# Value path of the attention block: padded value latents, direct PSUM-to-V3 copy, fewer replication DMAs, and a new order for value spreading and hidden-layer work on Pool and ScalarE

A Trainium2 kernel in raw Bass, reviewed for correctness before it was run.

## The reference

~~~python
import numpy as np
import jax
import jax.numpy as jnp
def _softmax(x, axis=-1):
    return jax.nn.softmax(x, axis=axis)
def _gelu(x):
    return jax.nn.gelu(x, approximate=True)
def _silu(x):
    return jax.nn.silu(x)
def _sigmoid(x):
    return jax.nn.sigmoid(x)
def _layernorm(x, axis=-1, eps=1e-05):
    m = jnp.mean(x, axis=axis, keepdims=True)
    v = jnp.var(x, axis=axis, keepdims=True)
    return (x - m) / jnp.sqrt(v + eps)
def _scatter_add(tgt, idx, src, axis=0):
    return tgt.at[idx].add(src)
def _segment_sum(src, seg, n):
    return jax.ops.segment_sum(src, seg, n)
kernel_name = 'mk_vit_tower_cls_d1_tok_img1024_r4_e984e3'
def setup_inputs(seed: int=0):
    np.random.seed(seed)
    _w = jnp.asarray
    def _rec_inputs():
        import jax
        import jax.numpy as jnp
        _rk = jax.random.key(seed)
        x = -0.00016672 + 0.999947 * jax.random.normal(jax.random.fold_in(_rk, 1), (32, 3, 96, 96), jnp.float32)
        cls_tok = 0.02 * jax.random.normal(jax.random.fold_in(_rk, 5), (1, 1, 256), jnp.float32)
        return (x, cls_tok)
    x, cls_tok = _rec_inputs()
    def _L0_tok_setup():
        import jax, jax.numpy as jnp
        import numpy as np
        P = 16
        def _patchify(x):
            B, C, H, W = x.shape
            gh, gw = (H // P, W // P)
            x = x.reshape(B, C, gh, P, gw, P)
            x = x.transpose(0, 2, 4, 1, 3, 5)
            return x.reshape(B, gh * gw, C * P * P)
        key = jax.random.key(seed)
        k1, k2, k3, k4, k5 = jax.random.split(key, 5)
        B, C, S = (64, 3, 96)
        lin_in, lout = (P * P * C, 256)
        n_patches = (S // P) ** 2
        return {'x': jax.random.normal(k1, (B, C, S, S), dtype=jnp.float32), 'W': jax.random.normal(k2, (lout, lin_in), dtype=jnp.float32) * 0.02, 'b': jax.random.normal(k3, (lout,), dtype=jnp.float32) * 0.02, 'class_token': jax.random.normal(k4, (1, 1, lout), dtype=jnp.float32) * 0.02, 'pos_embedding': jax.random.normal(k5, (1, n_patches + 1, lout), dtype=jnp.float32) * 0.02}
    _L0_tok_all = _L0_tok_setup()
    _L0_tok_in = {k: v for k, v in _L0_tok_all.items() if k in ('W', 'b', 'class_token', 'pos_embedding')}
    del _L0_tok_all
    def _L0_attn_setup():
        import jax, jax.numpy as jnp
        import numpy as np
        B, T, C = (2, 512, 256)
        LAT = 64
        N_HEAD = 16
        HEAD_DIM = C // N_HEAD
        SCALE = 1.0 / np.sqrt(HEAD_DIM).astype(np.float32)
        key = jax.random.key(seed)
        ks = jax.random.split(key, 9)
        s_in = 0.02
        return {'x': jax.random.normal(ks[0], (B, T, C), dtype=jnp.float32), 'wq_lat': jax.random.normal(ks[1], (C, LAT), dtype=jnp.float32) * s_in, 'wk_lat': jax.random.normal(ks[2], (C, LAT), dtype=jnp.float32) * s_in, 'wv_lat': jax.random.normal(ks[3], (C, LAT), dtype=jnp.float32) * s_in, 'wq_heads': jax.random.normal(ks[4], (LAT, C), dtype=jnp.float32) * s_in, 'wk_heads': jax.random.normal(ks[5], (LAT, C), dtype=jnp.float32) * s_in, 'wv_heads': jax.random.normal(ks[6], (LAT, C), dtype=jnp.float32) * s_in, 'w_proj': jax.random.normal(ks[7], (C, C), dtype=jnp.float32) * s_in, 'b_proj': jnp.zeros((C,), dtype=jnp.float32)}
    _L0_attn_all = _L0_attn_setup()
    _L0_attn_in = {k: v for k, v in _L0_attn_all.items() if k in ('wq_lat', 'wk_lat', 'wv_lat', 'wq_heads', 'wk_heads', 'wv_heads', 'w_proj', 'b_proj')}
    del _L0_attn_all
    def _L0_ffn_setup():
        import jax, jax.numpy as jnp
        import numpy as np
        D_MODEL = 256
        M = 64
        INNER = 16
        key = jax.random.key(seed)
        ks = jax.random.split(key, 9)
        def init(k, shape, fan_in):
            bound = 1.0 / np.sqrt(fan_in)
            return jax.random.uniform(k, shape, jnp.float32, -bound, bound)
        x = jax.random.normal(ks[0], (16, 1024, D_MODEL), dtype=jnp.float32)
        Win = init(ks[1], (D_MODEL, M), D_MODEL)
        bin_ = init(ks[2], (M,), D_MODEL)
        W1 = init(ks[3], (M, INNER), 1)
        b1 = init(ks[4], (M, INNER), 1)
        W2 = init(ks[5], (M, INNER), INNER)
        b2 = init(ks[6], (M,), INNER)
        Wout = init(ks[7], (M, D_MODEL), M)
        bout = init(ks[8], (D_MODEL,), M)
        return {'x': x, 'Win': Win, 'bin_': bin_, 'W1': W1, 'b1': b1, 'W2': W2, 'b2': b2, 'Wout': Wout, 'bout': bout}
    _L0_ffn_all = _L0_ffn_setup()
    _L0_ffn_in = {k: v for k, v in _L0_ffn_all.items() if k in ('Win', 'bin_', 'W1', 'b1', 'W2', 'b2', 'Wout', 'bout')}
    del _L0_ffn_all
    return {'x': x, 'cls_tok': cls_tok, 'L0_tok_W': _L0_tok_in['W'], 'L0_tok_b': _L0_tok_in['b'], 'L0_tok_class_token': _L0_tok_in['class_token'], 'L0_tok_pos_embedding': _L0_tok_in['pos_embedding'], 'L0_attn_wq_lat': _L0_attn_in['wq_lat'], 'L0_attn_wk_lat': _L0_attn_in['wk_lat'], 'L0_attn_wv_lat': _L0_attn_in['wv_lat'], 'L0_attn_wq_heads': _L0_attn_in['wq_heads'], 'L0_attn_wk_heads': _L0_attn_in['wk_heads'], 'L0_attn_wv_heads': _L0_attn_in['wv_heads'], 'L0_attn_w_proj': _L0_attn_in['w_proj'], 'L0_attn_b_proj': _L0_attn_in['b_proj'], 'L0_ffn_Win': _L0_ffn_in['Win'], 'L0_ffn_bin_': _L0_ffn_in['bin_'], 'L0_ffn_W1': _L0_ffn_in['W1'], 'L0_ffn_b1': _L0_ffn_in['b1'], 'L0_ffn_W2': _L0_ffn_in['W2'], 'L0_ffn_b2': _L0_ffn_in['b2'], 'L0_ffn_Wout': _L0_ffn_in['Wout'], 'L0_ffn_bout': _L0_ffn_in['bout']}
def reference(x, cls_tok, L0_tok_W, L0_tok_b, L0_tok_class_token, L0_tok_pos_embedding, L0_attn_wq_lat, L0_attn_wk_lat, L0_attn_wv_lat, L0_attn_wq_heads, L0_attn_wk_heads, L0_attn_wv_heads, L0_attn_w_proj, L0_attn_b_proj, L0_ffn_Win, L0_ffn_bin_, L0_ffn_W1, L0_ffn_b1, L0_ffn_W2, L0_ffn_b2, L0_ffn_Wout, L0_ffn_bout):
    import jax
    import jax.numpy as jnp
    def _L0_tok_ref(x, W, b, class_token, pos_embedding):
        import jax, jax.numpy as jnp
        import numpy as np
        P = 16
        def _patchify(x):
            B, C, H, W = x.shape
            gh, gw = (H // P, W // P)
            x = x.reshape(B, C, gh, P, gw, P)
            x = x.transpose(0, 2, 4, 1, 3, 5)
            return x.reshape(B, gh * gw, C * P * P)
        patches = _patchify(x)
        proj = jnp.einsum('bnk,dk->bnd', patches, W) + b
        B = x.shape[0]
        cls = jnp.broadcast_to(class_token, (B, 1, proj.shape[-1]))
        out = jnp.concatenate([cls, proj], axis=1) + pos_embedding
        return out
    def _L0_attn_ref(x, wq_lat, wk_lat, wv_lat, wq_heads, wk_heads, wv_heads, w_proj, b_proj):
        import jax, jax.numpy as jnp
        import numpy as np
        B, T, C = (2, 512, 256)
        LAT = 64
        N_HEAD = 16
        HEAD_DIM = C // N_HEAD
        SCALE = 1.0 / np.sqrt(HEAD_DIM).astype(np.float32)
        Bx, Tx, Cx = x.shape
        q = x @ wq_lat @ wq_heads
        k = x @ wk_lat @ wk_heads
        v = x @ wv_lat @ wv_heads
        q = q.reshape(Bx, Tx, N_HEAD, HEAD_DIM).transpose(0, 2, 1, 3)
        k = k.reshape(Bx, Tx, N_HEAD, HEAD_DIM).transpose(0, 2, 1, 3)
        v = v.reshape(Bx, Tx, N_HEAD, HEAD_DIM).transpose(0, 2, 1, 3)
        att = jnp.einsum('bhqd,bhkd->bhqk', q, k) * SCALE
        causal = jnp.tril(jnp.ones((Tx, Tx), dtype=bool))
        att = jnp.where(causal[None, None], att, -jnp.inf)
        att = jax.nn.softmax(att, axis=-1)
        y = jnp.einsum('bhqk,bhkd->bhqd', att, v)
        y = y.transpose(0, 2, 1, 3).reshape(Bx, Tx, Cx)
        return y @ w_proj + b_proj
    def _L0_ffn_ref(x, Win, bin_, W1, b1, W2, b2, Wout, bout):
        import jax, jax.numpy as jnp
        import numpy as np
        D_MODEL = 256
        M = 64
        INNER = 16
        s = jnp.einsum('btd,dm->btm', x, Win) + bin_
        h = jax.nn.relu(s[..., None] * W1 + b1)
        g = jnp.einsum('btmh,mh->btm', h, W2) + b2
        out = jnp.einsum('btm,md->btd', g, Wout) + bout
        return out
    h = _L0_tok_ref(x, L0_tok_W, L0_tok_b, L0_tok_class_token, L0_tok_pos_embedding)
    h = jnp.concatenate([jnp.broadcast_to(cls_tok, (h.shape[0], 1, h.shape[2])), h], axis=1)
    h = h + _L0_attn_ref(_layernorm(h, axis=-1), L0_attn_wq_lat, L0_attn_wk_lat, L0_attn_wv_lat, L0_attn_wq_heads, L0_attn_wk_heads, L0_attn_wv_heads, L0_attn_w_proj, L0_attn_b_proj)
    h = h + _L0_ffn_ref(_layernorm(h, axis=-1), L0_ffn_Win, L0_ffn_bin_, L0_ffn_W1, L0_ffn_b1, L0_ffn_W2, L0_ffn_b2, L0_ffn_Wout, L0_ffn_bout)
    return h
_drawn_inputs = setup_inputs
def setup_inputs(seed=0):
    import zlib
    import numpy as np
    out = dict(_drawn_inputs(seed))
    spreads = {'L0_attn_b_proj': (0.0, 0.304)}
    factors = {'cls_tok': 5.909,
     'L0_tok_class_token': 8.0,
     'L0_attn_wq_lat': 8.0,
     'L0_attn_wk_lat': 8.0,
     'L0_attn_wv_lat': 6.569,
     'L0_attn_wq_heads': 8.0,
     'L0_attn_wk_heads': 8.0,
     'L0_attn_wv_heads': 6.323,
     'L0_attn_w_proj': 6.434,
     'L0_ffn_bin_': 55.723,
     'L0_ffn_Win': 3.293,
     'L0_ffn_W1': 3.224,
     'L0_ffn_bout': 3.228}
    for name, (base, spread) in spreads.items():
        noise = np.random.default_rng([zlib.crc32(name.encode()), seed]).standard_normal(out[name].shape)
        drawn = base * np.exp(spread * noise) if base else spread * noise
        out[name] = jnp.asarray(drawn.astype(out[name].dtype))
    for name, factor in factors.items():
        out[name] = (out[name] * factor).astype(out[name].dtype)
    return out
~~~

## The kernel before

This version passed the check below.

Parts that the change does not touch are left out, as marked.

~~~python
from contextlib import ExitStack
import concourse.bass as bass
from concourse import mybir
F32 = mybir.dt.float32
BF16 = mybir.dt.bfloat16
ALU = mybir.AluOpType
ACT = mybir.ActivationFunctionType
AX_X = mybir.AxisListType.X
IMAGES = 32
PATCH = 16
GRID = 6
NP = GRID * GRID
T = NP + 2
D = 256
DC = D // 128
KIN = 3 * PATCH * PATCH
KC = KIN // 128
LAT = 64
HEADS = 16
HD = D // HEADS
STRIPS = HEADS // 2
ROWS = 4
M = 64
INNER = 16
KH = INNER // 2
QB = 4
NQ = IMAGES // QB
QT = QB * T
WARM = 9
HALF = QT // 2
S3 = 3
CH = [(0, 3), (3, 3), (6, 2)]
VW = HD + 1
EPS = 1e-5
SCALE = float(HD) ** -0.5
SMALL = {"ident": 128, "causal": T, "parity": 2, "side": 2, "block": STRIPS, "tok_bias": DC, "cls2": 2 * DC,
         "pos0": DC, "pos": DC * NP, "bproj": DC, "bout": DC, "fbin": 1, "fw1": KH, "fb1": KH, "fw2": KH, "fb2": 1}
ATT_W = {"wlat": DC * 3 * LAT, "wqk_heads": D, "wv_heads": D}
FFN_W = {"wproj": DC * D, "win": DC * 2 * M, "wout": D}
# ... lines 40 to 43 left out
def build(nc, xT, wT, small_in, att_w_in, ffn_w_in, out):
    with ExitStack() as ctx:
        def sb(name, shape, dt=F32):
            return ctx.enter_context(nc.sbuf_tensor(name, shape, dt))
        def ps(name, shape):
            return ctx.enter_context(nc.psum_tensor(name, shape, F32))
        def sem(name):
            return ctx.enter_context(nc.semaphore(name))
# ... lines 52 to 58 left out
        side = small[:, columns(SMALL, "side")]
        block = small[0:S3 * T, columns(SMALL, "block")]
        tok_bias = small[:, columns(SMALL, "tok_bias")]
        cls2 = small[:, columns(SMALL, "cls2")].rearrange("p (c n) -> p c n", c=DC)
# ... lines 63 to 67 left out
        fw1, fb1 = small[:, columns(SMALL, "fw1")], small[:, columns(SMALL, "fb1")]
        fw2, fb2 = small[:, columns(SMALL, "fw2")], small[:, columns(SMALL, "fb2")]
        wlat = att_w[:, columns(ATT_W, "wlat")].rearrange("p (c n) -> p c n", c=DC)
        wqk_heads = att_w[:, columns(ATT_W, "wqk_heads")]
        wvh = att_w[0:LAT, columns(ATT_W, "wv_heads")]
        wproj = ffn_w[:, columns(FFN_W, "wproj")].rearrange("p (c n) -> p c n", c=DC)
        win = ffn_w[:, columns(FFN_W, "win")].rearrange("p (c n) -> p c n", c=DC)
        wout = ffn_w[:, columns(FFN_W, "wout")]
        ident_bf = sb("ident_bf", [HALF, HALF], BF16)
        causal_bf = sb("causal_bf", [HALF, QB * 2, T], BF16)
        posb = sb("posb", [128, DC, NP])
        minus_half = sb("minus_half", [HALF, 2])
        warm = sb("warm", [1, 1])
        warm_in = sb("warm_in", [128, 512], BF16)
        x_sb = sb("x_sb", [128, KC, QB * NP])
        x1_sb = sb("x1_sb", [128, KC, QB * NP])
        hT = sb("hT", [128, DC, QB, T])
        h_bias = sb("h_bias", [128, NQ, DC, QT])
        st1 = sb("st1", [HALF, 2, 6])
        mv1 = sb("mv1", [HALF, 2, 2])
        ve1 = sb("ve1", [HALF, 2])
        rstd1 = sb("rstd1", [HALF, 2])
        xn = sb("xn", [HALF, 2, D])
        xnT = sb("xnT", [128, DC, QT])
        lat_qk = sb("lat_qk", [128, QT])
        lat_v = sb("lat_v", [LAT, QT])
        Qm = sb("Qm", [128, DC, QB, 2, T])
        Kz = sb("Kz", [128, DC, QB, 2, T])
        V = sb("V", [HALF, 2, D])
        V3 = sb("V3", [S3 * T, 2, 2, D])
        Vbd = sb("Vbd", [S3 * T, QB, STRIPS, 2, VW])
        smax = sb("smax", [HALF, ROWS, QB * 2])
        P = sb("P", [HALF, QB, STRIPS, T])
        PT = sb("PT", [S3 * T, QB, len(CH), 2 * T])
        rsum = sb("rsum", [64 + T, 2, STRIPS * 2])
        y = sb("y", [64 + T, 2, D])
        yT = sb("yT", [128, DC, QB, T])
        h2T = sb("h2T", [128, DC, QT])
        h2T_last = sb("h2T_last", [128, DC, QT])
        h2_bias = sb("h2_bias", [128, NQ, DC, QT])
        st2 = sb("st2", [HALF, 2, 6])
        mv2 = sb("mv2", [HALF, 2, 2])
        ve2 = sb("ve2", [HALF, 2])
        rstd2 = sb("rstd2", [HALF, 2])
        xn2 = sb("xn2", [HALF, 2, D])
        xn2T = sb("xn2T", [128, DC, QT])
        s = sb("s", [128, QT])
        hid = sb("hid", [128, KH, QT])
        hidw = sb("hidw", [128, KH + 1, QT])
        hid_last = sb("hid_last", [128, KH, QT])
        hidw_last = sb("hidw_last", [128, KH + 1, QT])
        g = sb("g", [128, QT])
        g_last = sb("g_last", [128, QT])
        o = sb("o", [128, DC, QT])
        o_last = sb("o_last", [128, DC, QT])
        bank = ps("bank", [128, 8, 512])
        def halves_in(n, width=QT):
            return bank[:, n, 0:DC * width].rearrange("p (c n) -> p c n", c=DC)
        def tiles_in(n):
            return bank[0:HALF, n, :].rearrange("p (t d) -> p t d", t=2)
        def PT_in(n):
            return bank[0:S3 * T, n, 0:2 * len(CH) * 2 * T].rearrange("p (b j n) -> p b j n", b=2, j=len(CH))
        def s_in(n):
            return bank[:, n, 0:QT]
        hT1_ps, hT2_ps, h1_ps = halves_in(5, QB * NP), halves_in(0, QB * NP), tiles_in(1)
        scores = bank[0:HALF, 0:ROWS, 0:QB * 2 * T].rearrange("p r (n k) -> p r n k", k=T)
        hT_ps = halves_in(4, QB * NP)
        PT_ps = [PT_in(0), PT_in(1)]
        xn2T_ps = halves_in(5)
        h_ps = tiles_in(2)
        y_ps = [bank[0:64 + T, 4 + t, 0:STRIPS * 2 * VW].rearrange("p (s a v) -> p s a v", s=STRIPS, a=2)
                for t in range(2)]
        s_ps = s_in(3)
        v_ps = tiles_in(6)
        yT_ps = [bank[:, u, 0:DC * 2 * T].rearrange("p (c t n) -> p c t n", c=DC, t=2) for u in range(2)]
        xnT_ps = halves_in(3)
        q_ps, k_ps = halves_in(4), halves_in(5)
        o_ps = halves_in(2)
        proj_ps = halves_in(6)
        lqk_ps = bank[:, 7, 0:QT]
        lv_ps = bank[0:LAT, 7, QT:2 * QT]
        h2_ps = tiles_in(5)
        w_tok_in = [sem("w_tok0_in"), sem("w_tok1_in")]
        small_in_sem, att_w_sem, ffn_w_sem = sem("small_in_sem"), sem("att_w_sem"), sem("ffn_w_sem")
        warm_set, warm_done = sem("warm_set"), sem("warm_done")
        x_in, x1_in = sem("x_in"), sem("x1_in")
        psum_clear, set_dve, set_pool = sem("psum_clear"), sem("set_dve"), sem("set_pool")
        hT_done, hT_kept = sem("hT_done"), sem("hT_kept")
        h_done = sem("h_done")
        st1_done, mv1_done, ve1_done, rstd1_done, xn_made = (
            sem("st1_done"), sem("mv1_done"), sem("ve1_done"), sem("rstd1_done"), sem("xn_made"))
        xnT_done, xnT_kept = sem("xnT_done"), sem("xnT_kept")
        lat_done, lat_kept = sem("lat_done"), sem("lat_kept")
        V_done, V_copied, V3_in, V_kept = sem("V_done"), sem("V_copied"), sem("V3_in"), sem("V_kept")
        V3_COUNT = 16 * S3 * 2
        Q_done, Q_kept = sem("Q_done"), sem("Q_kept")
        K_done, K_kept = sem("K_done"), sem("K_kept")
        S_done, max_done, sub_done, exp_done = sem("S_done"), sem("max_done"), sem("sub_done"), sem("exp_done")
        PT_done, PT_kept = sem("PT_done"), sem("PT_kept")
        y_done, rsum_done, y_made = sem("y_done"), sem("rsum_done"), sem("y_made")
        yT_done, yT_kept = sem("yT_done"), sem("yT_kept")
        proj_done, h2T_made, h2_done = sem("proj_done"), sem("h2T_made"), sem("h2_done")
        h_bias_made, h2_bias_made = sem("h_bias_made"), sem("h2_bias_made")
        st2_done, mv2_done, ve2_done, rstd2_done, xn2_made = (
            sem("st2_done"), sem("mv2_done"), sem("ve2_done"), sem("rstd2_done"), sem("xn2_made"))
        xn2T_done, xn2T_kept = sem("xn2T_done"), sem("xn2T_kept")
        s_done, s_kept = sem("s_done"), sem("s_kept")
        hid_made = sem("hid_made")
        affine_made = sem("affine_made")
        folded = sem("folded")
        hidw_dve_made = sem("hidw_dve_made")
        hidw_made, g_made = sem("hidw_made"), sem("g_made")
        o_done, o_made, o_out = sem("o_done"), sem("o_made"), sem("o_out")
        x_v = xT.rearrange("q p n -> q p n")
        SET_H = 1 + DC + 2
        SET_DVE = SET_H + 4
        blk = ctx.enter_context(nc.Block())
        def again(n):
            return not isinstance(n, int) or n >= 1
        def steps(eng, step):
            step(0, lambda n: 0 <= n < NQ)
            step(1, lambda n: 0 <= n < NQ)
            with eng.Fori(2, NQ - 2) as q:
                step(q, lambda n: True)
        LAST4, LAST3, LAST2, LAST = NQ - 4, NQ - 3, NQ - 2, NQ - 1
        ACT_PARTS = 2 * (LAST3 + 1) + 2
        @blk.sync
        def _(sp):
            sp.dma_start(x_sb[:].rearrange("p k n -> p (k n)"), x_v[0]).then_inc(x_in, 16)
            sp.dma_start(small[:], small_in).then_inc(small_in_sem, 16)
            sp.dma_start(x1_sb[:].rearrange("p k n -> p (k n)"), x_v[1]).then_inc(x1_in, 16)
            sp.dma_start(ffn_w[:], ffn_w_in).then_inc(ffn_w_sem, 16)
            sp.sem_inc(o_out, 16)
            def load(q):
                if isinstance(q, int) and q == 2:
                    sp.wait_ge(hT_done, 2)
                else:
                    sp.wait_ge(hT_done, 2 * q)
                sp.dma_start(x_sb[:].rearrange("p k n -> p (k n)"),
                             x_v[bass.ds(q, 1)].rearrange("a p n -> (a p) n")).then_inc(x_in, 16)
            def store(q, src=o):
                sp.wait_ge(o_made, q + 1)
                sp.dma_start(out[bass.ds(q, 1)].rearrange("a p n -> (a p) n"),
                             src[:].rearrange("p c n -> p (c n)")).then_inc(o_out, 16)
            def replicate_v(q):
                sp.wait_ge(V_copied, q + 1)
                for third in range(S3):
                    for u in range(2):
                        sp.dma_start(V3[third * T:(third + 1) * T, :, u, :], V[u * T:(u + 1) * T, :, :]).then_inc(V3_in, 16)
            def step(q, have):
                if not isinstance(q, int) or q > 0:
                    load(q + 2)
                replicate_v(q + 1)
                if have(q - 2):
                    store(q - 2)
            load(2)
            replicate_v(0)
            steps(sp, step)
            replicate_v(LAST)
            for q in (LAST4, LAST3, LAST2):
                store(q)
            store(LAST, src=o_last)
            sp.wait_ge(o_out, 16 * (NQ + 1))
        @blk.gpsimd
        def _(pool):
            pool.memset(minus_half[:], -0.5).then_inc(set_pool, 1)
            pool.memset(Vbd[:], 0.0).then_inc(set_pool, 1)
            pool.wait_ge(set_pool, 2)
            pool.wait_ge(small_in_sem, 16)
            for b in range(QB):
                pool.tensor_copy(Vbd[:, b, :, :, HD], block.unsqueeze(2).to_broadcast([S3 * T, STRIPS, 2]))\
                    .then_inc(set_pool, 1)
            def rstd(ve, r, ready, done, n):
                pool.wait_ge(ready, n + 1)
                pool.tensor_tensor(r[:], ve[:], minus_half[:], ALU.pow).then_inc(done, 1)
            def weigh_hidden(q, part, src=hid, dst=hidw, parts=None):
                rows = slice(part * KH // 2, (part + 1) * KH // 2)
                pool.wait_ge(hid_made, 2 * q + part + 1 if parts is None else parts)
                if again(q) and part == 0 and dst is hidw:
                    pool.wait_ge(g_made, q)
                pool.tensor_tensor(dst[:, rows, :], src[:, rows, :],
                                   fw2[:, rows].unsqueeze(2).to_broadcast([128, KH // 2, QT]), ALU.mult).then_inc(hidw_made, 1)
            def spread_v(q, first_quad=False):
                if not first_quad:
                    pool.wait_ge(y_done, 2 * q)
                pool.wait_ge(V3_in, V3_COUNT * (q + 1))
                for b in range(QB):
                    last = pool.tensor_tensor(
                        Vbd[:, b, :, :, 0:HD], V3[:, b // 2, b % 2, :].rearrange("p (s a d) -> p s a d", s=STRIPS, a=2),
                        block.unsqueeze(2).unsqueeze(3).to_broadcast([S3 * T, STRIPS, 2, HD]), ALU.mult)
                last.then_inc(V_kept, 1)
            def add_bproj(q):
                pool.wait_ge(hT_kept, 2 * q + 2)
                pool.tensor_tensor(h_bias[:, bass.ds(q, 1), :, :].rearrange("p a c n -> p (a c) n"),
                                   hT[:].rearrange("p c b t -> p c (b t)"),
                                   bproj.unsqueeze(2).to_broadcast([128, DC, QT]), ALU.add).then_inc(h_bias_made, 1)
            def add_bout(q, src=h2T):
                pool.wait_ge(h2T_made, q + 1)
                pool.tensor_tensor(h2_bias[:, bass.ds(q, 1), :, :].rearrange("p a c n -> p (a c) n"), src[:],
                                   boutb.unsqueeze(2).to_broadcast([128, DC, QT]), ALU.add).then_inc(h2_bias_made, 1)
            def rstd1_of(q):
                rstd(ve1, rstd1, ve1_done, rstd1_done, q)
            for q in range(2):
                add_bproj(q)
                rstd1_of(q)
            spread_v(0, first_quad=True)
            def step(q, have):
                if have(q + 2):
                    rstd1_of(q + 2)
                    add_bproj(q + 2)
                if have(q - 1):
                    weigh_hidden(q - 1, 0)
                if have(q + 1):
                    spread_v(q + 1)
                rstd(ve2, rstd2, ve2_done, rstd2_done, q)
                add_bout(q)
                if have(q - 1):
                    weigh_hidden(q - 1, 1)
            def fold_hidden(q):
                pool.wait_ge(hidw_made, 2 * q + 2)
                pool.tensor_tensor(hidw[:, KH // 2:KH, :], hidw[:, KH // 2:KH, :], hidw[:, 0:KH // 2, :],
                                   ALU.add).then_inc(folded, 1)
            steps(pool, step)
            spread_v(LAST)
            weigh_hidden(LAST3, 0)
            weigh_hidden(LAST3, 1)
            rstd(ve2, rstd2, ve2_done, rstd2_done, LAST2)
            fold_hidden(LAST3)
            rstd(ve2, rstd2, ve2_done, rstd2_done, LAST)
            add_bout(LAST2)
            weigh_hidden(LAST2, 0)
            add_bout(LAST, src=h2T_last)
            weigh_hidden(LAST, 0, src=hid_last, dst=hidw_last, parts=ACT_PARTS)
        @blk.scalar
        def _(act):
            for c in range(DC):
                act.dma_start(w_tok[:, c], wT[c]).then_inc(w_tok_in[c], 16)
            act.dma_start(att_w[:], att_w_in).then_inc(att_w_sem, 16)
            act.wait_ge(set_pool, 1)
            act.activation(warm[:], minus_half[0:1, 0:1], ACT.Exp).then_inc(warm_done, 1)
            act.wait_ge(small_in_sem, 16)
            def keep_xnT(q):
                act.wait_ge(xnT_done, q + 1)
                act.activation(xnT[:], xnT_ps, ACT.Copy).then_inc(xnT_kept, 1)
            def keep_lat(q):
                act.wait_ge(lat_done, q + 1)
                if again(q):
                    act.wait_ge(K_done, q)
                    act.wait_ge(V_done, q)
                act.activation(lat_qk[:], lqk_ps, ACT.Copy).then_inc(lat_kept, 1)
                act.activation(lat_v[:], lv_ps, ACT.Copy).then_inc(lat_kept, 1)
            def copy_v(q):
                if again(q):
                    act.wait_ge(V_kept, q)
                act.wait_ge(V_done, q + 1)
                act.activation(V[:], v_ps, ACT.Copy).then_inc(V_copied, 1)
            def keep_q(q):
                act.wait_ge(Q_done, q + 1)
                if again(q):
                    act.wait_ge(S_done, ROWS * q)
                for a in range(2):
                    act.activation(Qm[:, :, :, a, :].rearrange("p c b t -> p (c b) t"),
                                   q_ps.rearrange("p c (b t) -> p (c b) t", t=T), ACT.Copy,
                                   scale=parity[:, a:a + 1]).then_inc(Q_kept, 1)
            def keep_k(q):
                act.wait_ge(K_done, q + 1)
                for a in range(2):
                    act.activation(Kz[:, :, :, a, :].rearrange("p c b t -> p (c b) t"),
                                   k_ps.rearrange("p c (b t) -> p (c b) t", t=T), ACT.Copy,
                                   scale=side[:, a:a + 1]).then_inc(K_kept, 1)
            def exponentials(q, r):
                act.wait_ge(sub_done, ROWS * q + r + 1)
                Pr = P[:, :, 2 * r:2 * r + 2, :]
                act.activation(Pr, Pr, ACT.Exp, scale=SCALE).then_inc(exp_done, 1)
            def keep_PT(q, src=PT_ps):
                if again(q):
                    act.wait_ge(y_done, 2 * q)
                for i in range(2):
                    act.wait_ge(PT_done, 2 * q + i + 1)
                    act.activation(PT[:, 2 * i:2 * i + 2, :, :], src[i], ACT.Copy).then_inc(PT_kept, 1)
            def keep_yT(q):
                act.wait_ge(yT_done, q + 1)
                for u in range(2):
                    act.activation(yT[:].rearrange("p c (t u) n -> p c t u n", u=2)[:, :, :, u, :],
                                   yT_ps[u], ACT.Copy).then_inc(yT_kept, 1)
            def keep_xn2T(q, src=xn2T_ps):
                act.wait_ge(xn2T_done, q + 1)
                act.activation(xn2T[:], src, ACT.Copy).then_inc(xn2T_kept, 1)
            def keep_s(q, src=s_ps):
                act.wait_ge(s_done, q + 1)
# ... lines 358 to 362 left out
                act.activation(s[:], src, ACT.Identity, bias=fbin[:, 0:1]).then_inc(s_kept, 1)
            def hidden(q, part, dst=hid, ks=None):
                start, stop = part * KH // 2, (part + 1) * KH // 2
                if part == 0:
                    act.wait_ge(s_kept, q + 1)
                    if again(q) and dst is hid:
                        act.wait_ge(hidw_made, 2 * q)
                for k in ks or range(start, stop):
                    last = act.activation(dst[:, k, :], s[:], ACT.Relu, bias=fb1[:, k:k + 1], scale=fw1[:, k:k + 1])
                if k == stop - 1:
                    last.then_inc(hid_made, 1)
            keep_xnT(0)
            keep_lat(0)
            keep_q(0)
            keep_xnT(1)
            copy_v(0)
            for r in range(ROWS):
                exponentials(0, r)
            keep_lat(1)
            def step(q, have):
                if not isinstance(q, int) or q > 0:
                    for r in range(ROWS):
                        exponentials(q, r)
                keep_PT(q)
                if have(q - 1):
                    keep_xn2T(q - 1)
                    keep_s(q - 1)
                    hidden(q - 1, 0)
                if have(q + 1):
                    copy_v(q + 1)
                keep_yT(q)
                if have(q + 2):
                    keep_xnT(q + 2)
                if have(q + 1):
                    keep_q(q + 1)
                    keep_k(q + 1)
                if have(q - 1):
                    hidden(q - 1, 1)
                if have(q + 2):
                    keep_lat(q + 2)
            steps(act, step)
            exponentials(LAST2, 0)
            keep_q(LAST)
            exponentials(LAST2, 1)
            exponentials(LAST2, 2)
            exponentials(LAST2, 3)
            copy_v(LAST)
            keep_PT(LAST2, src=[PT_in(4), PT_in(7)])
            keep_xn2T(LAST3)
            for r in range(ROWS):
                exponentials(LAST, r)
            keep_s(LAST3, src=s_in(7))
            keep_PT(LAST, src=[PT_in(3), PT_in(6)])
            keep_yT(LAST2)
            hidden(LAST3, 0)
            hidden(LAST3, 1, ks=range(KH // 2, KH - 2))
            keep_yT(LAST)
            hidden(LAST3, 1, ks=range(KH - 2, KH))
            keep_xn2T(LAST2, src=halves_in(3))
            keep_s(LAST2, src=s_in(7))
            hidden(LAST2, 0)
            keep_xn2T(LAST, src=halves_in(0))
            keep_s(LAST, src=s_in(2))
            hidden(LAST, 0, dst=hid_last)
        @blk.vector
        def _(dve):
            dve.memset(warm_in[:], 0.0).then_inc(warm_set, 1)
            dve.memset(bank[:, 0:2, :], 0.0).then_inc(psum_clear, 1)
            dve.memset(bank[:, 3:7, DC * QT:], 0.0).then_inc(psum_clear, 1)
            dve.memset(rsum[:], 1.0).then_inc(set_dve, 1)
            dve.wait_ge(small_in_sem, 16)
# ... lines 434 to 447 left out
            def stats(src, st, mv, ve, st_done, mv_done, ve_done, n, ready):
# ... lines 449 to 451 left out
                dve.wait_ge(st_done, 2 * n + 2)
                dve.nop(nofuse=True)
                for t in range(2):
                    dve.bn_aggr(mv[:, t, :], st[:, t, :]).then_inc(mv_done, 1)
# ... lines 456 to 543 left out
            for values in (hidw, hidw_last):
                dve.tensor_copy(values[:, KH, :], fb2.to_broadcast([128, QT])).then_inc(set_dve, 1)
            stats1(0)
            keep_hT(1, hT1_ps)
# ... lines 548 to 551 left out
            keep_k(0, k_ps)
            def step(q, have):
                softmax(q)
                if have(q - 1):
                    normalize2(q - 1)
                    keep_hT(q + 2)
                if have(q + 2):
                    stats1(q + 2)
                weighted_values(q)
                if have(q + 2):
                    normalize1(q + 2)
                if have(q - 2):
                    sum_hidden(q - 2)
                    result(q - 2)
                residual2(q)
                stats2(q)
            def hidden_and_weigh(q, n, hid, hidw):
# ... lines 569 to 574 left out
                dve.scalar_tensor_tensor(hidw[:, rows, :], hid[:, rows, :], 0.0,
                                         fw2[:, rows].unsqueeze(2).to_broadcast([128, KH // 2, QT]),
                                         ALU.max, ALU.mult).then_inc(hidw_dve_made, 1)
            steps(dve, step)
# ... lines 579 to 586 left out
            residual2(LAST2)
            stats2(LAST2, src=tiles_in(2))
            residual2(LAST, dst=h2T_last)
            normalize2(LAST2, src=tiles_in(2))
            stats2(LAST)
            sum_folded(LAST3)
# ... lines 593 to 601 left out
        def _(pe):
            mm = pe.matmul
            pe.wait_ge(warm_set, 1)
            for _ in range(WARM):
                mm(bank[:, 7, :], warm_in[:, 0:128], warm_in[:], start=True, stop=True)
            def patches(q, c, src=x_sb, dst=hT_ps, ks=range(KC)):
                for k in ks:
                    last = mm(dst[:, c, :], w_tok[:, c, k, :], src[:, k, :], start=(k == 0), stop=(k == KC - 1))
                if KC - 1 in ks:
                    last.then_inc(hT_done, 1)
            def token_major(q, dst=h_ps):
                pe.wait_ge(hT_kept, 2 * q + 2)
                for t in range(2):
                    for c in range(DC):
                        last = pe.transpose(dst[:, t, c * 128:(c + 1) * 128],
                                            hT[:, c, 2 * t:2 * t + 2, :].rearrange("p b t -> p (b t)"), ident[:])
                last.then_inc(h_done, 1)
            def xn_transposes(q):
                for t in range(2):
                    pe.wait_ge(xn_made, 2 * q + t + 1)
                    for c in range(DC):
                        last = pe.transpose(xnT_ps[:, c, t * HALF:(t + 1) * HALF], xn[:, t, c * 128:(c + 1) * 128],
                                            ident[0:HALF, 0:HALF])
                last.then_inc(xnT_done, 1)
            def latents(q):
                pe.wait_ge(xnT_kept, q + 1)
                for c in range(DC):
                    mm(lqk_ps, wlat[:, c, 0:2 * LAT], xnT[:, c, :], start=(c == 0), stop=(c == DC - 1))
                for c in range(DC):
                    last = mm(lv_ps, wlat[:, c, 2 * LAT:3 * LAT], xnT[:, c, :],
                              start=(c == 0), stop=(c == DC - 1))
                last.then_inc(lat_done, 1)
            def values(q):
                pe.wait_ge(lat_kept, 2 * q + 2)
                for i in range(2):
                    last = mm(v_ps[:, i, :], lat_v[:, i * HALF:(i + 1) * HALF], wvh[:], start=True, stop=True)
                last.then_inc(V_done, 1)
            def queries_keys(q, k_dst=k_ps):
                pe.wait_ge(lat_kept, 2 * q + 2)
                for c in range(DC):
                    last = mm(q_ps[:, c, :], wqk_heads[0:LAT, c * 128:(c + 1) * 128],
                              lat_qk[0:LAT, :], start=True, stop=True)
                last.then_inc(Q_done, 1)
                for c in range(DC):
                    last = mm(k_dst[:, c, :], wqk_heads[LAT:128, c * 128:(c + 1) * 128],
                              lat_qk[LAT:128, :], start=True, stop=True)
                last.then_inc(K_done, 1)
            def all_scores(q):
                pe.wait_ge(Q_kept, 2 * q + 2)
                pe.wait_ge(K_kept, 2 * q + 2)
                for r in range(ROWS):
                    mm(scores[:, r, :, :].rearrange("p n k -> p (n k)"), ident_bf[:],
                       causal_bf[:].rearrange("p n k -> p (n k)"), start=True, stop=False, skip_group_check=True)
                for c in range(DC):
                    for b in range(QB):
                        for half in range(2):
                            r = 2 * c + half
                            rows = slice(64 * half, 64 * half + 64)
                            last = mm(scores[:, r, 2 * b:2 * b + 2, :].rearrange("p a k -> p (a k)"),
                                      Qm[rows, c, b, :, :].rearrange("p a t -> p (a t)"),
                                      Kz[rows, c, b, :, :].rearrange("p a t -> p (a t)"),
                                      start=False, stop=(b == QB - 1), skip_group_check=True)
                            if b == QB - 1:
                                last.then_inc(S_done, 1)
# ... lines 666 to 674 left out
            def attend(q, t):
# ... lines 676 to 678 left out
                for j, (s0, n) in enumerate(CH):
                    for a in range(2):
                        for u in range(2):
                            b = 2 * t + u
                            last = mm(y_ps[t][64 * u:64 * u + T, s0:s0 + n, a, :],
                                      PT[0:n * T, b, j, a * T:(a + 1) * T], Vbd[0:n * T, b, s0:s0 + n, a, :],
                                      start=True, stop=True)
                last.then_inc(y_done, 1)
            def y_transposes(q):
                pe.wait_ge(y_made, 2 * q + 2)
                pe.nop(nofuse=True)
                for t in range(2):
                    for c in range(DC):
# ... lines 692 to 695 left out
            def project(q):
                pe.wait_ge(yT_kept, 2 * q + 2)
                for c in range(DC):
                    for k in range(DC):
                        last = mm(proj_ps[:, c, :], wproj[:, k, c * 128:(c + 1) * 128],
                                  yT[:, k, :, :].rearrange("p b t -> p (b t)"), start=(k == 0), stop=(k == DC - 1))
                last.then_inc(proj_done, 1)
# ... lines 703 to 715 left out
            def ffn_in_product(q, dst=s_ps):
                pe.wait_ge(xn2T_kept, q + 1)
                for c in range(DC):
                    last = mm(dst, win[:, c, :], xn2T[:, c, :], start=(c == 0), stop=(c == DC - 1))
                last.then_inc(s_done, 1)
            def ffn_out_product(q, dst=o_ps, src=g):
                pe.wait_ge(g_made, q + 1)
                for c in range(DC):
                    last = mm(dst[:, c, :], wout[:, c * 128:(c + 1) * 128], src[:], start=True, stop=True)
                last.then_inc(o_done, 1)
            first_half, second_half = range(KC // 2), range(KC // 2, KC)
# ... lines 727 to 753 left out
            pe.wait_ge(ffn_w_sem, 16)
            def step(q, have):
                if not isinstance(q, int) or q > 0:
                    pe.wait_ge(x_in, 16 * (q + 2))
                    for c in range(DC):
                        patches(q + 2, c)
                p_transposes(q)
                if have(q - 1):
                    xn2_transposes(q - 1)
                if not isinstance(q, int) or q > 0:
                    token_major(q + 2)
                attend(q, 0)
                if have(q - 1):
                    pe.wait_ge(xn2T_kept, q)
                attend(q, 1)
                if have(q - 1):
                    ffn_in_product(q - 1)
                values(q + 1)
                y_transposes(q)
                if have(q - 1):
                    pe.wait_ge(s_kept, q)
                xn_transposes(q + 2)
                queries_keys(q + 1)
                if have(q - 2):
                    ffn_out_product(q - 2)
                pe.wait_ge(V_copied, q + 2)
                project(q)
                latents(q + 2)
                pe.wait_ge(K_kept, 2 * q + 4)
                h2_transposes(q)
                if have(q - 2):
                    pe.wait_ge(o_made, q - 1)
                all_scores(q + 1)
            steps(pe, step)
            queries_keys(LAST, k_dst=halves_in(7))
            values(LAST)
            pe.wait_ge(Q_kept, 2 * NQ)
            pe.wait_ge(K_kept, 2 * NQ)
            p_transposes(LAST2, dst=[PT_in(4), PT_in(7)])
            xn2_transposes(LAST3)
            all_scores(LAST)
            attend(LAST2, 0)
            pe.wait_ge(xn2T_kept, LAST3 + 1)
            attend(LAST2, 1)
            ffn_in_product(LAST3, dst=s_in(7))
            pe.wait_ge(sub_done, ROWS * LAST + 3)
            ffn_out_product(LAST4)
            pe.wait_ge(V_copied, NQ)
            p_transposes(LAST, dst=[PT_in(3), PT_in(6)])
            y_transposes(LAST2)
            attend(LAST, 0)
            attend(LAST, 1)
            project(LAST2)
            y_transposes(LAST)
            pe.wait_ge(o_made, LAST4 + 1)
            h2_transposes(LAST2, dst=tiles_in(2))
            project(LAST)
            h2_transposes(LAST, src=h2T_last)
            xn2_transposes(LAST2, dst=halves_in(3))
            pe.wait_ge(s_kept, LAST3 + 1)
            ffn_in_product(LAST2, dst=s_in(7))
            ffn_out_product(LAST3, dst=halves_in(4))
            xn2_transposes(LAST, dst=halves_in(0))
            ffn_in_product(LAST, dst=s_in(2))
            ffn_out_product(LAST2, dst=halves_in(1))
            ffn_out_product(LAST, dst=halves_in(6), src=g_last)
def kernel(**inputs):
    import numpy as np
    import concourse.bacc as bacc
    from concourse.bass_utils import run_bass_kernel_spmd as run
    a = {k: np.ascontiguousarray(v) for k, v in inputs.items()}
    def halves(v):
        return v.reshape(DC, 128, -1).transpose(1, 0, 2)
    x = a["x"].reshape(NQ, QB, 3, GRID, PATCH, GRID, PATCH).transpose(0, 2, 4, 6, 1, 3, 5)
    x = x.reshape(NQ, KC, 128, QB * NP).transpose(0, 2, 1, 3).reshape(NQ, 128, KC * QB * NP)
    t, f = "L0_attn_", "L0_ffn_"
    def pack(fields, parts):
# ... lines 831 to 838 left out
    small = {
# ... lines 840 to 842 left out
        "side": part // (2 * HD) % 2 == np.arange(2),
        "block": part[:S3 * T] // T == np.arange(STRIPS) % S3,
        "tok_bias": halves(a["L0_tok_b"][:, None]),
        "cls2": halves(np.concatenate([a["cls_tok"][0], a["L0_tok_class_token"][0]]).T),
# ... lines 847 to 875 left out
    for name, v in arrays.items():
        v = np.ascontiguousarray(v)
        feed["in_" + name] = v
        aps.append(nc.dram_tensor("in_" + name, v.shape, F32, kind="ExternalInput").ap())
    out = nc.dram_tensor("out", (NQ, 128, DC * QT), F32, kind="ExternalOutput").ap()
    build(nc, *aps, out)
    r = run(nc, [feed], core_ids=[0])
    o = r.results[0]["out"].reshape(NQ, 128, DC, QB, T).transpose(0, 3, 4, 2, 1)
    return np.ascontiguousarray(o.reshape(IMAGES, T, D))
~~~

## The change

The value product is laid out so that the two images of a pair land at PSUM partitions 0 and 64, which lets ScalarE copy both straight into the first third of `V3`. The staging tile `V` disappears, and only two SBUF-to-SBUF DMAs per quad are needed in place of six. To shorten the path to the next attention product, `spread_v` moves ahead of `weigh_hidden` on Pool, and `hidden(q - 1, 0)` moves behind the Q/K copies on ScalarE. Semaphore counts are rescaled to match.

~~~diff
--- before.py
+++ after.py
@@ -89,12 +89,11 @@
         rstd1 = sb("rstd1", [HALF, 2])
         xn = sb("xn", [HALF, 2, D])
         xnT = sb("xnT", [128, DC, QT])
         lat_qk = sb("lat_qk", [128, QT])
-        lat_v = sb("lat_v", [LAT, QT])
+        lat_v = sb("lat_v", [LAT, 2, 2, 64])
         Qm = sb("Qm", [128, DC, QB, 2, T])
         Kz = sb("Kz", [128, DC, QB, 2, T])
-        V = sb("V", [HALF, 2, D])
         V3 = sb("V3", [S3 * T, 2, 2, D])
         Vbd = sb("Vbd", [S3 * T, QB, STRIPS, 2, VW])
         smax = sb("smax", [HALF, ROWS, QB * 2])
         P = sb("P", [HALF, QB, STRIPS, T])
@@ -137,9 +136,9 @@
         h_ps = tiles_in(2)
         y_ps = [bank[0:64 + T, 4 + t, 0:STRIPS * 2 * VW].rearrange("p (s a v) -> p s a v", s=STRIPS, a=2)
                 for t in range(2)]
         s_ps = s_in(3)
-        v_ps = tiles_in(6)
+        v_ps = bank[0:64 + T, 6, :].rearrange("p (i d) -> p i d", i=2)
         yT_ps = [bank[:, u, 0:DC * 2 * T].rearrange("p (c t n) -> p c t n", c=DC, t=2) for u in range(2)]
         xnT_ps = halves_in(3)
         q_ps, k_ps = halves_in(4), halves_in(5)
         o_ps = halves_in(2)
@@ -158,9 +157,9 @@
             sem("st1_done"), sem("mv1_done"), sem("ve1_done"), sem("rstd1_done"), sem("xn_made"))
         xnT_done, xnT_kept = sem("xnT_done"), sem("xnT_kept")
         lat_done, lat_kept = sem("lat_done"), sem("lat_kept")
         V_done, V_copied, V3_in, V_kept = sem("V_done"), sem("V_copied"), sem("V3_in"), sem("V_kept")
-        V3_COUNT = 16 * S3 * 2
+        V3_COUNT = 16 * (S3 - 1)
         Q_done, Q_kept = sem("Q_done"), sem("Q_kept")
         K_done, K_kept = sem("K_done"), sem("K_kept")
         S_done, max_done, sub_done, exp_done = sem("S_done"), sem("max_done"), sem("sub_done"), sem("exp_done")
         PT_done, PT_kept = sem("PT_done"), sem("PT_kept")
@@ -209,12 +208,11 @@
                 sp.wait_ge(o_made, q + 1)
                 sp.dma_start(out[bass.ds(q, 1)].rearrange("a p n -> (a p) n"),
                              src[:].rearrange("p c n -> p (c n)")).then_inc(o_out, 16)
             def replicate_v(q):
-                sp.wait_ge(V_copied, q + 1)
-                for third in range(S3):
-                    for u in range(2):
-                        sp.dma_start(V3[third * T:(third + 1) * T, :, u, :], V[u * T:(u + 1) * T, :, :]).then_inc(V3_in, 16)
+                sp.wait_ge(V_copied, 2 * q + 2)
+                for third in range(1, S3):
+                    sp.dma_start(V3[third * T:(third + 1) * T], V3[0:T]).then_inc(V3_in, 16)
             def step(q, have):
                 if not isinstance(q, int) or q > 0:
                     load(q + 2)
                 replicate_v(q + 1)
@@ -231,9 +229,10 @@
         @blk.gpsimd
         def _(pool):
             pool.memset(minus_half[:], -0.5).then_inc(set_pool, 1)
             pool.memset(Vbd[:], 0.0).then_inc(set_pool, 1)
-            pool.wait_ge(set_pool, 2)
+            pool.memset(lat_v[:], 0.0).then_inc(set_pool, 1)
+            pool.wait_ge(set_pool, 3)
             pool.wait_ge(small_in_sem, 16)
             for b in range(QB):
                 pool.tensor_copy(Vbd[:, b, :, :, HD], block.unsqueeze(2).to_broadcast([S3 * T, STRIPS, 2]))\
                     .then_inc(set_pool, 1)
@@ -274,12 +273,12 @@
             def step(q, have):
                 if have(q + 2):
                     rstd1_of(q + 2)
                     add_bproj(q + 2)
+                if have(q + 1):
+                    spread_v(q + 1)
                 if have(q - 1):
                     weigh_hidden(q - 1, 0)
-                if have(q + 1):
-                    spread_v(q + 1)
                 rstd(ve2, rstd2, ve2_done, rstd2_done, q)
                 add_bout(q)
                 if have(q - 1):
                     weigh_hidden(q - 1, 1)
@@ -302,9 +301,9 @@
         def _(act):
             for c in range(DC):
                 act.dma_start(w_tok[:, c], wT[c]).then_inc(w_tok_in[c], 16)
             act.dma_start(att_w[:], att_w_in).then_inc(att_w_sem, 16)
-            act.wait_ge(set_pool, 1)
+            act.wait_ge(set_pool, 3)
             act.activation(warm[:], minus_half[0:1, 0:1], ACT.Exp).then_inc(warm_done, 1)
             act.wait_ge(small_in_sem, 16)
             def keep_xnT(q):
                 act.wait_ge(xnT_done, q + 1)
@@ -314,14 +313,15 @@
                 if again(q):
                     act.wait_ge(K_done, q)
                     act.wait_ge(V_done, q)
                 act.activation(lat_qk[:], lqk_ps, ACT.Copy).then_inc(lat_kept, 1)
-                act.activation(lat_v[:], lv_ps, ACT.Copy).then_inc(lat_kept, 1)
+                act.activation(lat_v[:, :, :, 0:T], lv_ps.rearrange("p (i u t) -> p i u t", i=2, u=2), ACT.Copy).then_inc(lat_kept, 1)
             def copy_v(q):
                 if again(q):
                     act.wait_ge(V_kept, q)
                 act.wait_ge(V_done, q + 1)
-                act.activation(V[:], v_ps, ACT.Copy).then_inc(V_copied, 1)
+                for u in range(2):
+                    act.activation(V3[0:T, :, u, :], v_ps[64 * u:64 * u + T], ACT.Copy).then_inc(V_copied, 1)
             def keep_q(q):
                 act.wait_ge(Q_done, q + 1)
                 if again(q):
                     act.wait_ge(S_done, ROWS * q)
@@ -386,9 +386,8 @@
                 keep_PT(q)
                 if have(q - 1):
                     keep_xn2T(q - 1)
                     keep_s(q - 1)
-                    hidden(q - 1, 0)
                 if have(q + 1):
                     copy_v(q + 1)
                 keep_yT(q)
                 if have(q + 2):
@@ -396,8 +395,9 @@
                 if have(q + 1):
                     keep_q(q + 1)
                     keep_k(q + 1)
                 if have(q - 1):
+                    hidden(q - 1, 0)
                     hidden(q - 1, 1)
                 if have(q + 2):
                     keep_lat(q + 2)
             steps(act, step)
@@ -633,9 +633,10 @@
                 last.then_inc(lat_done, 1)
             def values(q):
                 pe.wait_ge(lat_kept, 2 * q + 2)
                 for i in range(2):
-                    last = mm(v_ps[:, i, :], lat_v[:, i * HALF:(i + 1) * HALF], wvh[:], start=True, stop=True)
+                    last = mm(v_ps[:, i, :], lat_v[:, i, :, :].rearrange("p u t -> p (u t)")[:, 0:64 + T], wvh[:],
+                              start=True, stop=True)
                 last.then_inc(V_done, 1)
             def queries_keys(q, k_dst=k_ps):
                 pe.wait_ge(lat_kept, 2 * q + 2)
                 for c in range(DC):
@@ -775,9 +776,9 @@
                 xn_transposes(q + 2)
                 queries_keys(q + 1)
                 if have(q - 2):
                     ffn_out_product(q - 2)
-                pe.wait_ge(V_copied, q + 2)
+                pe.wait_ge(V_copied, 2 * q + 4)
                 project(q)
                 latents(q + 2)
                 pe.wait_ge(K_kept, 2 * q + 4)
                 h2_transposes(q)
@@ -797,9 +798,9 @@
             attend(LAST2, 1)
             ffn_in_product(LAST3, dst=s_in(7))
             pe.wait_ge(sub_done, ROWS * LAST + 3)
             ffn_out_product(LAST4)
-            pe.wait_ge(V_copied, NQ)
+            pe.wait_ge(V_copied, 2 * NQ)
             p_transposes(LAST, dst=[PT_in(3), PT_in(6)])
             y_transposes(LAST2)
             attend(LAST, 0)
             attend(LAST, 1)
~~~

## The check

The check is the build for the chip, then a run in the instruction-level simulator with its race detector on. The run must end, and the outputs must be finite and agree with the reference within bounds. The ways it can end:

A. it passes
B. a data race: two accesses to the same memory (SBUF, PSUM or DRAM) that nothing orders, a PSUM bank conflict among them
C. a semaphore race: a wait that different increments can meet, or an increment or clear that is not ordered with a wait and can change what the wait sees
D. deadlock or hang: instructions wait on each other for ever, whether the build finds the cycle, the simulator stops, or the run times out
E. NaN or inf turns up in an output or on the way
F. wrong values: finite, but they differ from the reference by more than the check allows
G. a read of memory that was never written or still holds another tile's data, or an access out of bounds
H. the build refuses the kernel: no space, an operand or instruction that the hardware rules do not allow, or a check of the builder such as low-precision accumulation
I. the chip stops the program with an error

## The review, before the run

Sizes: T = 38, QT = 152, HALF = 76, 64+T = 102, S3*T = 114, NQ = 8.

**Layout.** Token column b*T+t of `lv_ps` splits as `(i u t)` with b = 2i+u, and goes to `lat_v[:, i, u, t]`. The stationary slice `[:, 0:64 + T]` is 102 columns, so image u lands at partitions 64u..64u+37 of `v_ps[:, i, :]`. `copy_v` puts `v_ps[64u+t, i, d]` at `V3[t, i, u, d]`. `spread_v` reads `V3[:, b // 2, b % 2, :]`, the same index as before. Each activation has 38 partitions and shape [38, 2, 256] on both sides. Input starts are 0 and 64, and the output start is 0. A 38-partition access from 64 ends at 101.

**Uninitialised reads.** Columns 38..63 of `lat_v` are read by the matmul. `pool.memset(lat_v[:], 0.0)` fills them, and the copy touches only `0:T`. `act.wait_ge(set_pool, 3)` orders the memset before `keep_lat(0)`, and `lat_kept` carries that order to PE. Rows 38..63 of `v_ps` become zero and nobody reads them. `V3` rows 0..37 come from ScalarE and 38..113 from the DMAs, so all 114 are written.

**set_pool.** Its final count rises from 6 to 7. Pool's own wait is now 3, ahead of the `Vbd` ones column. An omitted PE wait at the old total would fire one copy early. `attend` should still be covered by `V_kept`, which a later Pool instruction raises. `spread_v` already relies on that ordering, since only its last of four writes increments.

**V_copied.** There are two increments per quad, and `copy_v` runs for 0, 1..6 and 7, giving 16. SP waits 2q+2. PE step q waits 2q+4, which means `copy_v(q + 1)` is complete. The tail waits 16. No wait is satisfied with only half a quad copied.

**V3_in.** Two DMAs of 16 give 32 per quad, matching `V3_COUNT`. The DMAs of q+1 cannot start before `spread_v(q)` has passed its wait: they need `copy_v(q + 1)`, which waits `V_kept` ≥ q+1. Completions of two quads therefore never mix.

**V3 reuse.** ScalarE now writes `V3[0:T]`, which the previous quad's DMAs and Pool read. The order is DMA, `V3_in`, `spread_v(q-1)`, `V_kept` ≥ q, `copy_v(q)`. Pool's read of ScalarE's rows is ordered through `V_copied`, SP and the DMA completion. This three-hop chain deserves the least trust, but every hop is a real wait.

**Bank 6.** `values(q + 1)` overwrites `v_ps` after `lat_kept` ≥ 2q+4. That comes from `keep_lat(q + 1)`, which stands after `copy_v(q)` on ScalarE. `project` and the tail's `PT_in(6)` wait on the doubled `V_copied`. The wider output now touches the fourth quadrant, but no other accumulation group is open in the bank. The zero-region rule in the Trainium skill's "PSUM — Partial Sum Buffer" page clears bits, not data, so the second `start=True` leaves half i = 0 intact.

**lat_v reuse.** `keep_lat(q)` still waits `V_done` ≥ q.

**New order, deadlock.** In step q, `copy_v(q + 1)` needs `V_kept` ≥ q+1 (Pool's previous step) and `values(q + 1)` on PE. `spread_v(q + 1)` needs that copy and `attend(q)`. Neither needs `hidden(q - 1, 0)`. The Q/K copies need `queries_keys(q + 1)`, behind `xn_transposes(q + 2)`. That needs `rstd1_of(q + 2)`, still first in Pool's step. DVE's `sum_hidden(q - 2)` should need the weighing from Pool's previous step, so the later weighing of q-1 does not hold it up. No cycle appears.

**New order, data.** In the steps, `s` is written by `keep_s` and read by both `hidden` parts before the next `keep_s`, whose wait for those reads should be in the lines left out. `hid` is still guarded by `hidw_made` ≥ 2(q-1).

**Space and numerics.** `V` gave back 2048 bytes per partition and `lat_v` grew by 416. The real values see the same products.

The residual doubts are an omitted wait on a rescaled semaphore and a builder rule on the 64-to-0 partition move.

A 90%, B 4%, C 1%, D 1%, E 0.5%, F 1%, G 1%, H 1%, I 0.5%.

Forecast: A.

## The result

The version passed the check.

## Which parts matter

Each of these was run through the same check:

- the change without its part at lines 235 to 306 (from `pool.wait_ge(set_pool, 2)`) of the kernel before: read memory that it had not written, or went out of bounds ("RuntimeError: Attempt to read data for sbuf tensor lat_v (id: 27) accessed memory that's partially uninitialized")
- the change without its part at lines 637 to 801 (from `last = mm(v_ps[:, i, :], lat_v[:, i * HALF:(i + 1) * HALF], wvh[:], st`) of the kernel before: was refused by the build ("IndexError: slice (Some(0), Some(76), None) for dimension 1 is out of range [0, 2] for [64, 2, 2, 64] /   line 881, in kernel: build(nc, *aps, out) /   line 601, in build: @blk.tensor")

## Why

The version passed. The new value path keeps its index map and rescales its counts consistently, and the unchanged waits still cover the buffers that now do a second job.

**Index map.** `lat_v[:, i, u, t]` holds image b = 2i+u. The slice `[:, 0:64 + T]` over the flattened `(u t)` axis has 102 columns, so image u lands at partitions 64u to 64u+37 of `v_ps`. `copy_v` writes `V3[0:T, :, u, :]`, and `spread_v` still reads `V3[:, b // 2, b % 2, :]`. Consumer and producer had to change shape together. With the part at lines 637 to 801 left out, the old slice `0:76` meets a dimension of size 2 and the build stops with the IndexError.

**The gap columns.** Columns 38 to 63 of `lat_v` are never written by `keep_lat`, yet the matmul reads them. `pool.memset(lat_v[:], 0.0)` fills them. With the part at lines 235 to 306 left out, the simulator reports `lat_v` as "partially uninitialized". A stationary column feeds only its own output row, and rows 38 to 63 of `v_ps` have no reader shown. The memset therefore makes the read legal; it does not change any value that is used.

**Order of the memset.** ScalarE waits `act.wait_ge(set_pool, 3)` before it ever writes `lat_v`. Pool's own `pool.wait_ge(set_pool, 3)` also stands before `rstd1_of(0)`, on whose result the first latents should depend; DVE's link in that chain is in lines left out. Whether the ScalarE wait alone could stay at 1 was not run.

**V_copied.** `copy_v` runs for quads 0 to 7 with two increments each, 16 in all. SP waits 2q+2, and PE waits 2q+4 in steps 0 to 5, then 16 in the tail. Had PE's wait stayed at `q + 2`, step 0 would be released by the two copies of quad 0. `project(0)` would still wait for `yT_kept` at 2, which ScalarE raises in `keep_yT(0)`, after `copy_v(1)` in its program order, so that second path appears to guard bank 6 as well. Had SP kept `q + 1`, the first DMA could read `V3[0:T]` with only u = 0 copied. Neither slip was run alone.

**V3 reuse.** ScalarE now overwrites `V3[0:T]`, which the previous quad's DMAs and Pool read. `act.wait_ge(V_kept, q)` covers both readers. `spread_v(q - 1)` raises `V_kept` only after it has waited for `V3_in` at 32q, the end of those DMAs. With the old `V3_COUNT` of 96, `spread_v(0)` would wait for 96 while quad 0 gives 32 and `copy_v(1)` waits on `V_kept`, so the kernel should hang; this was not run.

**New order.** `spread_v(q + 1)` needs `copy_v(q + 1)` and `attend(q)`, and both come from work that does not need `hidden(q - 1, 0)`. `weigh_hidden(q - 1, 0)` still waits on `hid_made`, and `hid` is still guarded by `hidw_made`.

**Not settled.** The first left-out run also restored the old Pool order and the old ScalarE wait, but it stopped at the uninitialised read and says nothing about either. The second also restored the old PE waits on `V_copied`, but it never got past the build. Any wait on `set_pool` in the lines left out, after the total rose from 6 to 7, is known to be sound only through the pass.

## On a chip

Nothing shown was run on a chip, so real timing remains open for the chain from ScalarE through SP and the DMAs to Pool. The Trainium skill's "PSUM — Partial Sum Buffer" page says that two engines on one bank and quadrant at once raise an error on hardware. The waits that keep PE off bank 6 while ScalarE reads it, `V_copied` and `yT_kept` among them, therefore matter there too.

## The review in hindsight

The forecast was right. The deciding steps were the count of `V_copied` (eight quads, two increments, 16, against 2q+2, 2q+4 and 16) and the chain that protects `V3[0:T]` through `V_kept` and `V3_in`. The review also picked out "Columns 38..63 of `lat_v` are read by the matmul" and named the memset as what fills them. The left-out run, which stopped on a "partially uninitialized" `lat_v`, agrees with that; its message names neither the columns nor the instruction.

One small incompleteness: it credited only `act.wait_ge(set_pool, 3)` with ordering the memset before `keep_lat(0)`. Pool's own wait ahead of `rstd1_of(0)` appears to give a second path to the same order. That does not weaken the conclusion. Its three "should" statements, on `V_kept` covering `attend`, on `sum_hidden` and on the wait of `keep_s` for the reads of `s`, rest on lines left out, and the pass is what supports them.

## What to carry to other kernels

When a layout is padded so that pieces land at chosen partitions, find who reads the padding and make sure something writes it first, even if the result rows are never used; for a matmul like the one here, the simulator refuses the read itself. When one copy becomes two, recount every wait on its semaphore over all trips, prologue and tail included. When a staging buffer is removed, check that the old guard also covers every reader of the buffer now written directly. A run with several edits left out settles only the first thing that stops it.
